# Complete raw-semaphore transformer block: layer norm, RoPE attention with split-bf16 scores, and a top-2 mixture of experts, for 4 x 1024 tokens

A Trainium2 kernel in raw Bass, reviewed for correctness before it was run.

## The reference

~~~python
import numpy as np
import jax
import jax.numpy as jnp
def _softmax(x, axis=-1):
    return jax.nn.softmax(x, axis=axis)
def _gelu(x):
    return jax.nn.gelu(x, approximate=True)
def _silu(x):
    return jax.nn.silu(x)
def _sigmoid(x):
    return jax.nn.sigmoid(x)
def _layernorm(x, axis=-1, eps=1e-05):
    m = jnp.mean(x, axis=axis, keepdims=True)
    v = jnp.var(x, axis=axis, keepdims=True)
    return (x - m) / jnp.sqrt(v + eps)
def _scatter_add(tgt, idx, src, axis=0):
    return tgt.at[idx].add(src)
def _segment_sum(src, seg, n):
    return jax.ops.segment_sum(src, seg, n)
kernel_name = 'mk_prb_d1_jaxref_r8_ddfff2'
def setup_inputs(seed: int=0):
    np.random.seed(seed)
    _w = jnp.asarray
    def _L0_attn_setup():
        import jax, jax.numpy as jnp
        import numpy as np
        D_MODEL = 128
        N_HEADS = 16
        HEAD_DIM = D_MODEL // N_HEADS
        ROPE_BASE = 10000.0
        def _rope(q, k):
            S, Dh = (q.shape[1], q.shape[-1])
            inv_freq = 1.0 / ROPE_BASE ** (jnp.arange(0, Dh, 2, dtype=jnp.float32) / Dh)
            t = jnp.arange(S, dtype=jnp.float32)
            freqs = jnp.outer(t, inv_freq)
            emb = jnp.concatenate([freqs, freqs], axis=-1)
            cos = jnp.cos(emb)[None, :, None, :]
            sin = jnp.sin(emb)[None, :, None, :]
            def rotate_half(v):
                v1, v2 = (v[..., :Dh // 2], v[..., Dh // 2:])
                return jnp.concatenate([-v2, v1], axis=-1)
            return (q * cos + rotate_half(q) * sin, k * cos + rotate_half(k) * sin)
        key = jax.random.key(seed)
        ks = jax.random.split(key, 5)
        B, S = (1, 512)
        scale = 1.0 / np.sqrt(D_MODEL)
        x = jax.random.normal(ks[0], (B, S, D_MODEL), dtype=jnp.float32)
        Wq = jax.random.normal(ks[1], (D_MODEL, D_MODEL), dtype=jnp.float32) * scale
        Wk = jax.random.normal(ks[2], (D_MODEL, D_MODEL), dtype=jnp.float32) * scale
        Wv = jax.random.normal(ks[3], (D_MODEL, D_MODEL), dtype=jnp.float32) * scale
        Wo = jax.random.normal(ks[4], (D_MODEL, D_MODEL), dtype=jnp.float32) * scale
        return {'x': x, 'Wq': Wq, 'Wk': Wk, 'Wv': Wv, 'Wo': Wo}
    _L0_attn_in = _L0_attn_setup()
    def _L0_ffn_setup():
        import jax, jax.numpy as jnp
        import numpy as np
        B, N, C, F, E, K = (2, 256, 128, 512, 8, 2)
        key = jax.random.key(seed)
        k = jax.random.split(key, 6)
        xavier1 = float(np.sqrt(6.0 / (C + F)))
        xavier2 = float(np.sqrt(6.0 / (F + C)))
        return {'x': jax.random.normal(k[0], (B, N, C), dtype=jnp.float32), 'router_w': jax.random.normal(k[1], (E, C), dtype=jnp.float32) * 0.01, 'w1': jax.random.uniform(k[2], (E, F, C), dtype=jnp.float32, minval=-xavier1, maxval=xavier1), 'b1': jnp.zeros((E, F), dtype=jnp.float32), 'w2': jax.random.uniform(k[3], (E, C, F), dtype=jnp.float32, minval=-xavier2, maxval=xavier2), 'b2': jnp.zeros((E, C), dtype=jnp.float32)}
    _L0_ffn_in = _L0_ffn_setup()
    _d = {'L0_attn_x': _L0_attn_in['x'], 'L0_attn_Wq': _L0_attn_in['Wq'], 'L0_attn_Wk': _L0_attn_in['Wk'], 'L0_attn_Wv': _L0_attn_in['Wv'], 'L0_attn_Wo': _L0_attn_in['Wo'], 'L0_ffn_router_w': _L0_ffn_in['router_w'], 'L0_ffn_w1': _L0_ffn_in['w1'], 'L0_ffn_b1': _L0_ffn_in['b1'], 'L0_ffn_w2': _L0_ffn_in['w2'], 'L0_ffn_b2': _L0_ffn_in['b2']}
    _x0 = _d['L0_attn_x']
    _d['L0_attn_x'] = jax.random.normal(jax.random.fold_in(jax.random.key(seed), 1), (4, 1024, 128), dtype=_x0.dtype)
    del _x0
    return _d
def reference(L0_attn_x, L0_attn_Wq, L0_attn_Wk, L0_attn_Wv, L0_attn_Wo, L0_ffn_router_w, L0_ffn_w1, L0_ffn_b1, L0_ffn_w2, L0_ffn_b2):
    def _L0_attn_ref(x, Wq, Wk, Wv, Wo):
        import jax, jax.numpy as jnp
        import numpy as np
        D_MODEL = 128
        N_HEADS = 16
        HEAD_DIM = D_MODEL // N_HEADS
        ROPE_BASE = 10000.0
        def _rope(q, k):
            S, Dh = (q.shape[1], q.shape[-1])
            inv_freq = 1.0 / ROPE_BASE ** (jnp.arange(0, Dh, 2, dtype=jnp.float32) / Dh)
            t = jnp.arange(S, dtype=jnp.float32)
            freqs = jnp.outer(t, inv_freq)
            emb = jnp.concatenate([freqs, freqs], axis=-1)
            cos = jnp.cos(emb)[None, :, None, :]
            sin = jnp.sin(emb)[None, :, None, :]
            def rotate_half(v):
                v1, v2 = (v[..., :Dh // 2], v[..., Dh // 2:])
                return jnp.concatenate([-v2, v1], axis=-1)
            return (q * cos + rotate_half(q) * sin, k * cos + rotate_half(k) * sin)
        B, S, _ = x.shape
        H, Dh = (N_HEADS, HEAD_DIM)
        q = (x @ Wq.T).reshape(B, S, H, Dh)
        k = (x @ Wk.T).reshape(B, S, H, Dh)
        v = (x @ Wv.T).reshape(B, S, H, Dh)
        q, k = _rope(q, k)
        scale = 1.0 / np.sqrt(Dh)
        scores = jnp.einsum('bqhd,bkhd->bhqk', q, k) * scale
        causal = jnp.triu(jnp.ones((S, S), dtype=bool), k=1)
        scores = jnp.where(causal, -jnp.inf, scores)
        attn = jax.nn.softmax(scores, axis=-1)
        out = jnp.einsum('bhqk,bkhd->bqhd', attn, v).reshape(B, S, H * Dh)
        return out @ Wo.T
    def _L0_ffn_ref(x, router_w, w1, b1, w2, b2):
        import jax, jax.numpy as jnp
        import numpy as np
        B, N, C, F, E, K = (2, 256, 128, 512, 8, 2)
        Bb, Nn, Cc = x.shape
        x_flat = x.reshape(-1, Cc)
        logits = jnp.einsum('tc,ec->te', x_flat, router_w)
        probs = jax.nn.softmax(logits, axis=-1)
        top_w, top_idx = jax.lax.top_k(probs, K)
        top_w = top_w / (jnp.sum(top_w, axis=-1, keepdims=True) + 1e-09)
        h = jnp.einsum('tc,efc->tef', x_flat, w1) + b1[None]
        h = jax.nn.relu(h)
        y = jnp.einsum('tef,ecf->tec', h, w2) + b2[None]
        sel = jnp.take_along_axis(y, top_idx[:, :, None], axis=1)
        out = jnp.einsum('tkc,tk->tc', sel, top_w)
        return out.reshape(Bb, Nn, Cc)
    x = L0_attn_x
    xn = _layernorm(x, axis=-1)
    x = x + _L0_attn_ref(xn, L0_attn_Wq, L0_attn_Wk, L0_attn_Wv, L0_attn_Wo) + _L0_ffn_ref(xn, L0_ffn_router_w, L0_ffn_w1, L0_ffn_b1, L0_ffn_w2, L0_ffn_b2)
    return x
_drawn_inputs = setup_inputs
def setup_inputs(seed=0):
    import zlib
    import numpy as np
    out = dict(_drawn_inputs(seed))
    spreads = {'L0_ffn_b1': (0.0, 0.1), 'L0_ffn_b2': (0.0, 0.1)}
    factors = {}
    for name, (base, spread) in spreads.items():
        noise = np.random.default_rng([zlib.crc32(name.encode()), seed]).standard_normal(out[name].shape)
        drawn = base * np.exp(spread * noise) if base else spread * noise
        out[name] = jnp.asarray(drawn.astype(out[name].dtype))
    for name, factor in factors.items():
        out[name] = (out[name] * factor).astype(out[name].dtype)
    return out
~~~

## The kernel

A first version; none has passed the check yet.

The kernel computes x + attention(xn) + MoE(xn) in one five-engine block program with hand-written semaphores. Queries and keys are split into three bf16 parts and stacked into 72 contraction rows. Two further rows subtract the row maximum inside the matmul, so that Exp reads PSUM directly. Attention runs as 16 units of four heads, with the max pass of the next unit interleaved into the current one. The FFN evaluates all experts densely and weights each by its gate; the b2 bias enters through a block-diagonal matmul ahead of the output projection.

~~~python
from contextlib import ExitStack
import concourse.bass as bass
from concourse import mybir
F32 = mybir.dt.float32
BF16 = mybir.dt.bfloat16
ACT = mybir.ActivationFunctionType
ALU = mybir.AluOpType
AX_X = mybir.AxisListType.X
P = 128
B, S, C = 4, 1024, 128
T = S // P
NT = B * T
H, DH = 16, 8
HG = 4
G = H // HG
UNITS = B * G
E, F = 8, 512
FC = F // P
HALF = 512
PARTS = 3
KROWS = PARTS * PARTS * DH
KALL = KROWS + 2
SCALE = DH ** -0.5
BIG = 1e30
EPS = 1e-5
class Steps:
    def __init__(self, eng, sem, base=0):
        self.eng, self.sem, self.base, self.n = eng, sem, base, 0
    def done(self, ins):
        ins.then_inc(self.sem, 1)
        self.n += 1
    def settle(self):
        self.eng.wait_ge(self.sem, self.base + self.n)
def max_items():
    items = [(0, [0, 1, 2, 3], P), (1, [0, 1, 2, 3], 2 * P)]
    items += [(qb, hs, HALF) for qb in (2, 3) for hs in ([0, 1], [2, 3])]
    items += [(qb, [h], 2 * HALF) for qb in range(4, T) for h in range(HG)]
    return items
def attention_steps():
    return [(c, kb, max(0, kb - 4 * c) * P) for c in range(2) for kb in range(4 * c + 4)]
def block_program(nc, x, wq, wqs, wk, wks, wv, wo, router, w1, b1, w2, b2, cos_t, sin_t, consts, out,
                  parts_d, heads_d):
    ctx = ExitStack()
    with ctx:
        def sb(name, shape, dt=F32):
            return ctx.enter_context(nc.sbuf_tensor(name, shape, dt))
        def psum(name, shape):
            return ctx.enter_context(nc.psum_tensor(name, shape, F32))
        def sem(name):
            return ctx.enter_context(nc.semaphore(name))
        ITEMS, STEPS = max_items(), attention_steps()
        NI, NS = len(ITEMS), len(STEPS)
        MI = NI + 1
        W_END = 8
        x_all = sb("x_all", [P, NT, C])
        xn = sb("xn", [P, T, C])
        xc = sb("xc", [P, T, C])
        sq = sb("sq", [P, T, C])
        xnT = sb("xnT", [P, S])
        xnT_all = sb("xnT_all", [P, B * S])
        tq = sb("tq", [P, S])
        tk = sb("tk", [P, S])
        qr = sb("qr", [P, S])
        kr = sb("kr", [P, S])
        qsplit = sb("qsplit", [P, PARTS, S], BF16)
        ksplit = sb("ksplit", [P, PARTS, S], BF16)
        cos_s = sb("cos_s", [P, S])
        sin_s = sb("sin_s", [P, S])
        w_proj = sb("w_proj", [P, 6, C])
        w_router = sb("w_router", [P, E])
        stat = sb("stat", [P, 4, T])
        v_all = sb("v_all", [P, UNITS, T, HG * DH])
        logits = sb("logits", [P, NT, E])
        r_a = sb("r_a", [P, NT, E])
        r_b = sb("r_b", [P, NT, E])
        one1 = sb("one1", [P, NT, E])
        one2 = sb("one2", [P, NT, E])
        gates = sb("gates", [P, NT, E])
        r_s = sb("r_s", [P, 4, NT])
        const_s = sb("const_s", [P, 2 * P + E])
        ident = const_s[:, 0:P]
        em8 = const_s[:, 2 * P:2 * P + E]
        ident_b = sb("ident_b", [P, P], BF16)
        mask_b = sb("mask_b", [P, P], BF16)
        eps_s = sb("eps_s", [P, 1])
        qstk = [sb(f"qstk{i}", [KALL, HG, S], BF16) for i in range(2)]
        kstk = [sb(f"kstk{i}", [KALL, HG, S], BF16) for i in range(2)]
        probs = [sb(f"probs{i}", [P, HG, HALF]) for i in range(3)]
        vst = [sb(f"vst{i}", [P, T, HG, 32]) for i in range(2)]
        oraw = [sb(f"oraw{i}", [P, HALF]) for i in range(2)]
        mx = [sb(f"mx{i}", [P, HG, T]) for i in range(2)]
        mneg = [sb(f"mneg{i}", [P, P], BF16) for i in range(2)]
        mrow = [sb(f"mrow{i}", [2 * HG * T, P], BF16) for i in range(2)]
        w1_s = [sb(f"w1_s{i}", [P, F]) for i in range(2)]
        w2_s = [sb(f"w2_s{i}", [P, FC, C]) for i in range(2)]
        b1_s = sb("b1_s", [P, E, FC])
        hid = sb("hid", [P, FC, HALF])
        b2_blk = sb("b2_blk", [P, NT // 2, C])
        gT = sb("gT", [P, 2, P])
        bank = ctx.enter_context(nc.psum_tensor("bank", [P, 8, HALF], F32))
        pair = [bank[:, 2 * i:2 * i + 2, :].rearrange("p a b -> p (a b)") for i in range(4)]
        st = [bank[:, i, :] for i in range(3)]
        pv = bank[:, 3, :]
        ms = [pair[2], pair[3]]
        names = """x_loaded w_loaded tab_loaded const_loaded ln_step ln_centered ln_squared ln_varsum ln_std xn_ready
        xnT_made xnT_ready q_made qs_made k_made ks_made v_made logits_made v_copied logits_copied
        roped q_first q_rest k_first k_rest q_split k_split q_used qs_used k_used ks_used scratch_written
        consts_ready pool_step rt_step rt_shifted rt_exped gates_ready ones_ready
        scores_made scores_read mneg_ready
        diag_seen scoresT_made probs_made diag_masked probs_used heads_copied v_staged
        ffn_b_loaded hid_made hid_ready y_made y_added gT_made gT_copied
        rec_ready att_ready proj_made out_ready out_stored xnT_kept""".split()
        s = {n: sem(n) for n in names}
        mrow_stored = [sem(f"mrow_stored{i}") for i in range(2)]
        stack_loaded = [sem(f"stack_loaded{i}") for i in range(2)]
        heads_stored = [sem(f"heads_stored{i}") for i in range(2)]
        w1_loaded = [sem(f"w1_loaded{i}") for i in range(2)]
        heads_loaded = [sem(f"heads_loaded{i}") for i in range(2)]
        block = ctx.enter_context(nc.Block())
        LN = 3
        def st_of(n):
            return st[n % 3]
        def item_slots(j):
            lo, hi = j * NI // W_END, (j + 1) * NI // W_END
            return range(lo, hi) if j < W_END else ()
        @block.sync
        def _(sp):
            sp.dma_start(const_s[:], consts).then_inc(s["const_loaded"], 16)
            sp.dma_start(x_all[:, 0:T, :], x[0:S, :].rearrange("(t p) c -> p t c", p=P)).then_inc(s["x_loaded"], 16)
            for n, w in enumerate((wq, wqs, wk, wks, wv, wo)):
                sp.dma_start(w_proj[:, n, :], w).then_inc(s["w_loaded"], 16)
            sp.dma_start(w_router[:], router).then_inc(s["w_loaded"], 16)
            for tab, src in ((cos_s, cos_t), (sin_s, sin_t)):
                for h in range(H):
                    sp.dma_start(tab[h * DH:(h + 1) * DH, :], src).then_inc(s["tab_loaded"], 16)
            sp.wait_ge(s["x_loaded"], 16)
            for b in range(1, B):
                sp.dma_start(x_all[:, b * T:(b + 1) * T, :],
                             x[b * S:(b + 1) * S, :].rearrange("(t p) c -> p t c", p=P)).then_inc(s["x_loaded"], 16)
                sp.wait_ge(s["x_loaded"], 16 * (b + 1))
            sp.dma_start(b1_s[:], b1).then_inc(s["ffn_b_loaded"], 16)
            sp.wait_ge(s["ones_ready"], 1)
            for t in range(NT // 2):
                sp.dma_start(b2_blk[t * E:(t + 1) * E, t, :], b2).then_inc(s["ffn_b_loaded"], 16)
            with sp.Fori(0, B) as b:
                for n, (ready, tile) in enumerate(((s["q_split"], qsplit), (s["k_split"], ksplit))):
                    sp.wait_ge(ready, b + 1)
                    sp.dma_start(parts_d[n, :, bass.ds(b * G, G), :, :].rearrange("a g r s -> (g r) a s"),
                                 tile[:]).then_inc(s["scratch_written"], 16)
            sp.wait_ge(s["scratch_written"], 32 * B)
            def load_stacks(u, par):
                for a in range(PARTS):
                    for r in range(PARTS):
                        at = (a * PARTS + r) * DH
                        for n, stk, part in ((0, qstk[par], a), (1, kstk[par], r)):
                            src = parts_d[n, part, bass.ds(u, 1), :, :]
                            sp.dma_start(stk[at:at + DH, :, :], src.rearrange("o (h d) s -> (o d) h s", d=DH)
                                         ).then_inc(stack_loaded[par], 16)
            def store_max_rows(u, par):
                sp.wait_ge(s["scores_read"], (u + 1) * MI)
                for n in range(2):
                    sp.dma_start(qstk[par][KROWS + n:KROWS + n + 1, :, :].rearrange("o h (t q) -> o (h t) q", q=P),
                                 mrow[par][n * HG * T:(n + 1) * HG * T, :]).then_inc(mrow_stored[par], 16)
            def store_heads(u, c):
                sp.wait_ge(s["heads_copied"], 2 * u + c + 1)
                for h in range(HG):
                    sp.dma_start(heads_d[bass.ds(u, 1), h, :, c * HALF:(c + 1) * HALF].rearrange("u r q -> (u r) q"),
                                 oraw[c][32 * h:32 * h + DH + 1, :]).then_inc(heads_stored[c], 16)
            def unit(i, j, last=False):
                u = 2 * i + j
                nxt = (1 - j)
                if not last:
                    sp.wait_ge(s["scoresT_made"], u * (NS * HG))
                    load_stacks(u + 1, nxt)
                store_heads(u, 0)
                if not last:
                    store_max_rows(u + 1, nxt)
                store_heads(u, 1)
            def load_expert(e):
                sp.dma_start(w1_s[e % 2][:], w1[e]).then_inc(w1_loaded[e % 2], 16)
                sp.dma_start(w2_s[e % 2][:], w2[e]).then_inc(w1_loaded[e % 2], 16)
            load_expert(0)
            load_expert(1)
            load_stacks(0, 0)
            store_max_rows(0, 0)
            unit(0, 0)
            unit(0, 1)
            with sp.Fori(1, UNITS // 2 - 1) as i:
                unit(i, 0)
                unit(i, 1)
            unit(UNITS // 2 - 1, 0)
            unit(UNITS // 2 - 1, 1, last=True)
            for e in range(2, E):
                sp.wait_ge(s["y_made"], B * 2 * (e - 1))
                load_expert(e)
            for b in range(B):
                o, d = (xc, sq)[b % 2], (xn, hid)[b % 2]
                for c in range(2):
                    if b == 0:
                        sp.wait_ge(heads_stored[c], 64 * UNITS)
                if b >= 2:
                    sp.wait_ge(s["proj_made"], b - 1)
                if b == 1:
                    sp.wait_ge(s["y_made"], 2 * B * E)
                for h in range(H):
                    u = b * G + h // HG
                    sp.dma_start(o[h * DH:(h + 1) * DH, :, :].rearrange("p t c -> p (t c)"),
                                 heads_d[u, h % HG, 0:DH, :]).then_inc(heads_loaded[b % 2], 16)
                    dv = d[:, :, :].rearrange("p t c -> p (t c)")
                    sp.dma_start(dv[h * DH:(h + 1) * DH, 0:S],
                                 heads_d[u, h % HG, DH:DH + 1, :].broadcast_to([DH, S])
                                 ).then_inc(heads_loaded[b % 2], 16)
            for b in range(B):
                sp.wait_ge(s["out_ready"], b + 1)
                sp.dma_start(out[b * S:(b + 1) * S, :].rearrange("(t p) c -> p t c", p=P),
                             x_all[:, b * T:(b + 1) * T, :]).then_inc(s["out_stored"], 16)
            sp.wait_ge(s["out_stored"], 16 * B)
        @block.gpsimd
        def _(pool):
            k = Steps(pool, s["pool_step"])
            for i in range(2):
                k.done(pool.memset(kstk[i][64:KALL, :, :], 1.0))
                k.settle()
            k.done(pool.memset(b2_blk[:], 0.0))
            k.settle()
            pool.sem_inc(s["ones_ready"], 1)
            for i in range(2):
                k.done(pool.memset(mneg[i][:], 0.0))
                k.settle()
                k.done(pool.memset(vst[i][:], 0.0))
                k.settle()
                k.done(pool.memset(vst[i][:, :, :, DH:DH + 1], 1.0))
                k.settle()
            k.done(pool.memset(eps_s[:], EPS))
            k.settle()
            pool.wait_ge(s["const_loaded"], 16)
            k.done(pool.tensor_copy(ident_b[:], const_s[:, 0:P]))
            k.settle()
            k.done(pool.tensor_copy(mask_b[:], const_s[:, P:2 * P]))
            k.settle()
            pool.sem_inc(s["consts_ready"], 1)
            with pool.Fori(0, B) as b:
                pool.wait_ge(s["xnT_ready"], b + 1)
                pool.tensor_copy(xnT_all[:, bass.ds(b * S, S)], xnT[:]).then_inc(s["xnT_kept"], 1)
            def stage_v(u, par):
                pool.tensor_copy(vst[par][:, :, :, 0:DH],
                                 v_all[:, bass.ds(u, 1), :, :].rearrange("p o t (h d) -> p (o t) h d", d=DH)
                                 ).then_inc(s["v_staged"], 1)
            def unit(u, par, first, last):
                if not last:
                    if not first:
                        pool.wait_ge(s["probs_used"], u * NS)
                    stage_v(u + 1, 1 - par)
                for n, (c, kb, q0) in enumerate(STEPS):
                    if kb >= 4 * c:
                        pool.wait_ge(s["probs_made"], (u * NS + n + 1) * HG)
                        pool.sem_inc(s["diag_seen"], 1)
                        t = probs[n % 3][:, :, q0:q0 + P]
                        pool.affine_select(out=t, in_=t, compare_op=ALU.is_ge, fill=0.0, base=0,
                                           pattern=[[0, HG], [1, P]], channel_multiplier=-1
                                           ).then_inc(s["diag_masked"], 1)
            pool.wait_ge(s["v_copied"], B)
            stage_v(0, 0)
            unit(0, 0, True, False)
            unit(1, 1, False, False)
            with pool.Fori(1, UNITS // 2 - 1) as i:
                unit(2 * i, 0, False, False)
                unit(2 * i + 1, 1, False, False)
            unit(UNITS - 2, 0, False, False)
            unit(UNITS - 1, 1, False, True)
        @block.scalar
        def _(act):
            act.wait_ge(s["consts_ready"], 1)
            with act.Fori(0, B) as b:
                act.wait_ge(s["ln_centered"], b + 1)
                nc.scalar.activation(sq[:], xc[:], ACT.Square).then_inc(s["ln_squared"], 1)
                act.wait_ge(s["ln_varsum"], b + 1)
                nc.scalar.activation(stat[:, 2, :], stat[:, 1, :], ACT.Sqrt, bias=eps_s[:], scale=1.0 / C
                                     ).then_inc(s["ln_std"], 1)
                act.wait_ge(s["xnT_made"], b + 1)
                act.wait_ge(s["logits_made"], b)
                act.wait_ge(s["xnT_kept"], b)
                nc.scalar.copy(xnT[:], pair[0]).then_inc(s["xnT_ready"], 1)
                act.wait_ge(s["scratch_written"], 32 * b)
                act.wait_ge(s["roped"], 2 * b + 1)
                nc.scalar.copy(qsplit[:, 0, :], qr[:]).then_inc(s["q_first"], 1)
                act.wait_ge(s["roped"], 2 * b + 2)
                nc.scalar.copy(ksplit[:, 0, :], kr[:]).then_inc(s["k_first"], 1)
                act.wait_ge(s["v_made"], b + 1)
                nc.scalar.copy(v_all[:, bass.ds(b * G, G), :, :].rearrange("p g t e -> p t g e"),
                               pair[1].rearrange("p (t g e) -> p t g e", t=T, g=G)).then_inc(s["v_copied"], 1)
                act.wait_ge(s["q_rest"], b + 1)
                nc.scalar.copy(qsplit[:, 1, :], qr[:]).then_inc(s["q_first"], 1)
                act.wait_ge(s["k_rest"], b + 1)
                nc.scalar.copy(ksplit[:, 1, :], kr[:]).then_inc(s["k_first"], 1)
                act.wait_ge(s["logits_made"], b + 1)
                nc.scalar.copy(logits[:, bass.ds(b * T, T), :],
                               pair[2][:, 0:T * E].rearrange("p (t e) -> p t e", e=E)).then_inc(s["logits_copied"], 1)
            act.wait_ge(s["rt_shifted"], 1)
            nc.scalar.activation(r_b[:], r_a[:], ACT.Exp).then_inc(s["rt_exped"], 1)
            def unit(u, lead):
                for n, (c, kb, q0) in enumerate(STEPS):
                    if n >= 3 or not lead:
                        act.wait_ge(s["probs_used"], u * NS + n - 2)
                    for h in range(HG):
                        at = n * HG + h
                        act.wait_ge(s["scoresT_made"], u * (NS * HG) + at + 1)
                        nc.scalar.activation(probs[n % 3][:, h, q0:HALF], st_of(at)[:, 0:HALF - q0], ACT.Exp,
                                             scale=SCALE).then_inc(s["probs_made"], 1)
            unit(0, True)
            with act.Fori(1, UNITS) as u:
                unit(u, False)
            for e in range(E):
                if e == 0:
                    act.wait_ge(s["ffn_b_loaded"], 16 * (1 + NT // 2))
                with act.Fori(0, NT // 4) as i:
                    n = e * (NT // 4) + i
                    act.wait_ge(s["y_made"], n)
                    for f in range(FC):
                        act.wait_ge(s["hid_made"], n * FC + f + 1)
                        nc.scalar.activation(hid[:, f, :], bank[:, f, :], ACT.Relu, bias=b1_s[:, e, f:f + 1]
                                             ).then_inc(s["hid_ready"], 1)
        @block.vector
        def _(dve):
            v = nc.vector
            dve.wait_ge(s["tab_loaded"], 16 * 2 * H)
            with dve.Fori(0, B) as b:
                k = Steps(dve, s["ln_step"], b * LN)
                xb = x_all[:, bass.ds(b * T, T), :]
                dve.wait_ge(s["x_loaded"], 16 * (b + 1))
                k.settle()
                k.done(v.reduce_sum(stat[:, 0, :], xb, AX_X))
                k.settle()
                k.done(v.tensor_scalar(stat[:, 3, :], stat[:, 0, :], 1.0 / C, None, ALU.mult))
                k.settle()
                v.tensor_tensor(xc[:], xb, stat[:, 3, :].unsqueeze(2).broadcast_to([P, T, C]), ALU.subtract
                                ).then_inc(s["ln_centered"], 1)
                dve.wait_ge(s["ln_squared"], b + 1)
                v.reduce_sum(stat[:, 1, :], sq[:], AX_X).then_inc(s["ln_varsum"], 1)
                dve.wait_ge(s["ln_std"], b + 1)
                k.done(v.reciprocal(stat[:, 3, :], stat[:, 2, :]))
                k.settle()
                dve.wait_ge(s["ln_centered"], b + 1)
                dve.wait_ge(s["xnT_made"], b)
                v.tensor_tensor(xn[:], xc[:], stat[:, 3, :].unsqueeze(2).broadcast_to([P, T, C]), ALU.mult
                                ).then_inc(s["xn_ready"], 1)
                for made, mades, used, useds, ps, pss, t, r in (
                        ("q_made", "qs_made", "q_used", "qs_used", pair[1], pair[2], tq, qr),
                        ("k_made", "ks_made", "k_used", "ks_used", pair[3], pair[0], tk, kr)):
                    dve.wait_ge(s[made], b + 1)
                    dve.wait_ge(s["q_split" if t is tq else "k_split"], b)
                    v.tensor_tensor(t[:], ps, cos_s[:], ALU.mult).then_inc(s[used], 1)
                    dve.wait_ge(s[mades], b + 1)
                    v.tensor_tensor(r[:], pss, sin_s[:], ALU.mult).then_inc(s[useds], 1)
                    dve.wait_ge(s[used], b + 1)
                    dve.wait_ge(s[useds], b + 1)
                    v.tensor_tensor(r[:], r[:], t[:], ALU.add).then_inc(s["roped"], 1)
                for first, rest, split, r, parts, n in (("q_first", "q_rest", "q_split", qr, qsplit, 1),
                                                        ("k_first", "k_rest", "k_split", kr, ksplit, 2)):
                    dve.wait_ge(s["roped"], 2 * b + n)
                    dve.wait_ge(s[first], 2 * b + 1)
                    v.tensor_tensor(r[:], r[:], parts[:, 0, :], ALU.subtract).then_inc(s[rest], 1)
                for first, rest, split, r, parts in (("q_first", "q_rest", "q_split", qr, qsplit),
                                                     ("k_first", "k_rest", "k_split", kr, ksplit)):
                    dve.wait_ge(s[first], 2 * b + 2)
                    dve.wait_ge(s[rest], b + 1)
                    v.tensor_tensor(parts[:, 2, :], r[:], parts[:, 1, :], ALU.subtract).then_inc(s[split], 1)
                assert k.n == LN
            k = Steps(dve, s["rt_step"])
            def wide(col):
                return r_s[:, col, :].unsqueeze(2).broadcast_to([P, NT, E])
            em = em8.unsqueeze(1).broadcast_to([P, NT, E])
            dve.wait_ge(s["logits_copied"], B)
            k.done(v.reduce_max(r_s[:, 0, :], logits[:], AX_X))
            k.settle()
            v.tensor_tensor(r_a[:], logits[:], wide(0), ALU.subtract).then_inc(s["rt_shifted"], 1)
            dve.wait_ge(s["rt_exped"], 1)
            k.done(v.reduce_sum(r_s[:, 1, :], r_b[:], AX_X))
            k.settle()
            k.done(v.reciprocal(r_s[:, 0, :], r_s[:, 1, :]))
            k.settle()
            k.done(v.tensor_tensor(r_b[:], r_b[:], wide(0), ALU.mult))
            for col, one in ((2, one1), (3, one2)):
                k.settle()
                k.done(v.reduce_max(r_s[:, col, :], r_b[:], AX_X))
                k.settle()
                k.done(v.tensor_tensor(r_a[:], r_b[:], wide(col), ALU.is_equal))
                k.settle()
                k.done(v.tensor_tensor(r_a[:], r_a[:], em, ALU.mult))
                k.settle()
                k.done(v.tensor_reduce(r_s[:, 1, :], r_a[:], AX_X, ALU.min))
                k.settle()
                k.done(v.tensor_tensor(one[:], em, wide(1), ALU.is_equal))
                if col == 2:
                    k.settle()
                    k.done(v.scalar_tensor_tensor(r_b[:], one[:], -2.0, r_b[:], ALU.mult, ALU.add))
            k.settle()
            k.done(v.scalar_tensor_tensor(r_s[:, 0, :], r_s[:, 2, :], 1e-9, r_s[:, 3, :], ALU.add, ALU.add))
            k.settle()
            k.done(v.reciprocal(r_s[:, 1, :], r_s[:, 0, :]))
            for col in (2, 3):
                k.settle()
                k.done(v.tensor_tensor(r_s[:, col, :], r_s[:, col, :], r_s[:, 1, :], ALU.mult))
            k.settle()
            k.done(v.tensor_tensor(gates[:], one1[:], wide(2), ALU.mult))
            k.done(v.tensor_tensor(r_b[:], one2[:], wide(3), ALU.mult))
            k.settle()
            v.tensor_tensor(gates[:], gates[:], r_b[:], ALU.add).then_inc(s["gates_ready"], 1)
            dve.wait_ge(s["consts_ready"], 1)
            def read_item(u, par, n):
                qb, hs, step = ITEMS[n]
                w = (qb + 1) * P
                at = ms[(par * MI + n) % 2]
                dve.wait_ge(s["scores_made"], u * MI + n + 1)
                src = at[:, 0:w] if len(hs) == 1 else at[:, 0:len(hs) * step].rearrange(
                    "p (h w) -> p h w", w=step)[:, :, 0:w]
                v.reduce_max(mx[par][:, hs[0]:hs[-1] + 1, qb], src, AX_X).then_inc(s["scores_read"], 1)
            def split_max(u, par):
                dve.wait_ge(s["scores_read"], u * MI + NI)
                m = mx[par][:].rearrange("p h t -> p (h t)")
                w = HG * T
                v.tensor_scalar(mneg[par][:, 0:w], m, -1.0, None, ALU.mult).then_inc(s["mneg_ready"], 1)
                dve.wait_ge(s["mneg_ready"], 2 * u + 1)
                v.scalar_tensor_tensor(mneg[par][:, w:2 * w], m, -1.0, mneg[par][:, 0:w], ALU.mult, ALU.subtract
                                       ).then_inc(s["mneg_ready"], 1)
            def copy_rows(u, par, seen):
                dve.wait_ge(s["scores_made"], u * MI + MI)
                if seen:
                    dve.wait_ge(mrow_stored[par], 16 * u if par == 0 else 16 * (u - 1))
                src = ms[(par * MI + NI) % 2][0:2 * HG * T, 0:P // 2].bitcast(BF16)
                dve.wait_ge(s["mneg_ready"], 2 * u + 2)
                v.tensor_copy(mrow[par][:], src).then_inc(s["scores_read"], 1)
            def heads_out(u, c, first):
                dve.wait_ge(s["probs_used"], u * NS + (4, NS)[c])
                if not first:
                    dve.wait_ge(heads_stored[c], 64 * u)
                v.tensor_copy(oraw[c][:], pv).then_inc(s["heads_copied"], 1)
            def unit(u, par, first, last):
                for j in range(NS):
                    if not last:
                        for n in item_slots(j):
                            read_item(u + 1, 1 - par, n)
                        if j == W_END - 1:
                            split_max(u + 1, 1 - par)
                        if j == W_END:
                            copy_rows(u + 1, 1 - par, not (first and par == 0))
                    if j == 3:
                        heads_out(u, 0, first and par == 0)
                    if j == NS - 1:
                        heads_out(u, 1, first and par == 0)
            for n in range(NI):
                read_item(0, 0, n)
            split_max(0, 0)
            copy_rows(0, 0, False)
            unit(0, 0, True, False)
            unit(1, 1, True, False)
            with dve.Fori(1, UNITS // 2 - 1) as i:
                unit(2 * i, 0, False, False)
                unit(2 * i + 1, 1, False, False)
            unit(UNITS - 2, 0, False, False)
            unit(UNITS - 1, 1, False, True)
            for e in range(E):
                with dve.Fori(0, NT // 4) as i:
                    n = e * (NT // 4) + i
                    dve.wait_ge(s["y_made"], n + 1)
                    dve.wait_ge(s["y_added"], n * 4)
                    for t in range(4):
                        xt = x_all[:, bass.ds(i * 4 + t, 1), :].rearrange("p o c -> p (o c)")
                        v.scalar_tensor_tensor(xt, bank[:, 4, t * C:(t + 1) * C],
                                               gates[:, bass.ds(i * 4 + t, 1), e], xt, ALU.mult, ALU.add
                                               ).then_inc(s["y_added"], 1)
            dve.wait_ge(s["gT_made"], 1)
            v.tensor_copy(gT[:].rearrange("p a b -> p (a b)"), bank[:, 5, 0:2 * P]).then_inc(s["gT_copied"], 1)
            for b in range(B):
                o, d = (xc, sq)[b % 2], (xn, hid)[b % 2]
                o2 = o[:].rearrange("p t c -> p (t c)")
                d2 = d[:].rearrange("p t c -> p (t c)")[:, 0:S]
                dve.wait_ge(heads_loaded[b % 2], 16 * 2 * H * (b // 2 + 1))
                v.reciprocal(d2, d2).then_inc(s["rec_ready"], 1)
                dve.wait_ge(s["rec_ready"], b + 1)
                v.tensor_tensor(o2, o2, d2, ALU.mult).then_inc(s["att_ready"], 1)
                dve.wait_ge(s["proj_made"], b + 1)
                if b == 0:
                    dve.wait_ge(s["y_added"], NT * E)
                xt = x_all[:, b * T:(b + 1) * T, :].rearrange("p t c -> p (t c)")
                v.tensor_tensor(xt, pair[b % 2], xt, ALU.add).then_inc(s["out_ready"], 1)
        @block.tensor
        def _(pe):
            mm = nc.tensor.matmul
            pe.wait_ge(s["const_loaded"], 16)
            pe.wait_ge(s["w_loaded"], 16 * 7)
            with pe.Fori(0, B) as b:
                pe.wait_ge(s["xn_ready"], b + 1)
                pe.wait_ge(s["ks_used"], b)
                for t in range(T):
                    last = nc.tensor.transpose(pair[0][:, t * P:(t + 1) * P], xn[:, t, :], ident)
                last.then_inc(s["xnT_made"], 1)
                pe.wait_ge(s["xnT_ready"], b + 1)
                for w, ps, made, free in ((0, 1, "q_made", "v_copied"), (1, 2, "qs_made", "logits_copied"),
                                          (2, 3, "k_made", "k_used"), (3, 0, "ks_made", None)):
                    if free:
                        pe.wait_ge(s[free], b)
                    for c in range(2):
                        last = mm(pair[ps][:, c * HALF:(c + 1) * HALF], w_proj[:, w, :],
                                  xnT[:, c * HALF:(c + 1) * HALF], start=True, stop=True)
                    last.then_inc(s[made], 1)
                pe.wait_ge(s["q_used"], b + 1)
                for t in range(T):
                    last = mm(pair[1][:, t * C:(t + 1) * C], xnT[:, t * P:(t + 1) * P], w_proj[:, 4, :],
                              start=True, stop=True)
                last.then_inc(s["v_made"], 1)
                pe.wait_ge(s["qs_used"], b + 1)
                for t in range(T):
                    last = mm(pair[2][:, t * E:(t + 1) * E], xnT[:, t * P:(t + 1) * P], w_router[:],
                              start=True, stop=True)
                last.then_inc(s["logits_made"], 1)
            def score_item(u, par, n):
                qb, hs, step = ITEMS[n]
                w = (qb + 1) * P
                at = ms[(par * MI + n) % 2]
                if not (isinstance(u, int) and u * MI + n < 2):
                    pe.wait_ge(s["scores_read"], u * MI + n - 1)
                for i, h in enumerate(hs):
                    lhsT = qstk[par][0:KROWS, h, qb * P:(qb + 1) * P]
                    for k0 in range(0, w, HALF):
                        k1 = min(w, k0 + HALF)
                        mm(at[:, i * step + k0:i * step + k1], lhsT, kstk[par][0:KROWS, h, k0:k1],
                           start=True, stop=k1 < w)
                    last = mm(at[:, i * step + qb * P:i * step + w], ident_b[:], mask_b[:], start=False, stop=True)
                last.then_inc(s["scores_made"], 1)
            def turn_max(u, par):
                pe.wait_ge(s["mneg_ready"], 2 * u + 2)
                pe.wait_ge(s["scores_read"], u * MI + NI - 1)
                nc.tensor.transpose(ms[(par * MI + NI) % 2][:, 0:P // 2].bitcast(BF16), mneg[par][:],
                                    ident_b[:]).then_inc(s["scores_made"], 1)
            def scores(u, par, n, first):
                c, kb, q0 = STEPS[n]
                for h in range(HG):
                    at = n * HG + h
                    if not (first and at < 3):
                        pe.wait_ge(s["probs_made"], u * (NS * HG) + at - 2)
                    mm(st_of(at)[:, 0:HALF - q0], kstk[par][:, h, kb * P:(kb + 1) * P],
                       qstk[par][:, h, c * HALF + q0:(c + 1) * HALF], start=True, stop=True
                       ).then_inc(s["scoresT_made"], 1)
            def products(u, par, n, first):
                c, kb, q0 = STEPS[n]
                if n == 0:
                    pe.wait_ge(s["v_staged"], u + 1)
                if kb == 0 and not (first and c == 0):
                    pe.wait_ge(s["heads_copied"], 2 * u + c)
                pe.wait_ge(s["probs_made"], u * (NS * HG) + (n + 1) * HG)
                if kb >= 4 * c:
                    pe.wait_ge(s["diag_masked"], u * 8 + c * 4 + (kb - 4 * c) + 1)
                for h in range(HG):
                    last = mm(pv[32 * h:32 * h + 32, q0:HALF], vst[par][:, kb, h, :], probs[n % 3][:, h, q0:HALF],
                              start=kb == 0, stop=kb == 4 * c + 3)
                last.then_inc(s["probs_used"], 1)
                if kb == 4 * c + 3:
                    return True
            LEAD = 2
            def unit(u, par, first, last):
                for j in range(NS):
                    if j < NS - LEAD:
                        scores(u, par, j + LEAD, False)
                    elif not last:
                        if j == NS - LEAD:
                            pe.wait_ge(mrow_stored[1 - par], mrow_count(u + 1, 1 - par))
                        scores(u + 1, 1 - par, j + LEAD - NS, False)
                    if not last:
                        if j == 0:
                            pe.wait_ge(stack_loaded[1 - par], stack_count(u + 1, 1 - par))
                        for n in item_slots(j):
                            score_item(u + 1, 1 - par, n)
                        if j == W_END:
                            turn_max(u + 1, 1 - par)
                    products(u, par, j, first)
            def mrow_count(u, par):
                return 16 * (u + 2) if par == 0 else 16 * (u + 1)
            def stack_count(u, par):
                n = 16 * 2 * PARTS * PARTS // 2
                return n * (u + 2) if par == 0 else n * (u + 1)
            pe.wait_ge(s["v_copied"], B)
            pe.wait_ge(s["logits_copied"], B)
            pe.wait_ge(s["k_used"], B)
            pe.wait_ge(s["ks_used"], B)
            pe.wait_ge(s["consts_ready"], 1)
            pe.wait_ge(stack_loaded[0], stack_count(0, 0))
            for n in range(NI):
                score_item(0, 0, n)
            turn_max(0, 0)
            pe.wait_ge(mrow_stored[0], mrow_count(0, 0))
            for n in range(LEAD):
                scores(0, 0, n, True)
            unit(0, 0, True, False)
            unit(1, 1, False, False)
            with pe.Fori(1, UNITS // 2 - 1) as i:
                unit(2 * i, 0, False, False)
                unit(2 * i + 1, 1, False, False)
            unit(UNITS - 2, 0, False, False)
            unit(UNITS - 1, 1, False, True)
            pe.wait_ge(s["heads_copied"], 2 * UNITS)
            for e in range(E):
                pe.wait_ge(w1_loaded[e % 2], 32 * (e // 2 + 1))
                with pe.Fori(0, NT // 4) as i:
                    n = e * (NT // 4) + i
                    for f in range(FC):
                        mm(bank[:, f, :], w1_s[e % 2][:, f * P:(f + 1) * P], xnT_all[:, bass.ds(i * HALF, HALF)],
                           start=True, stop=True).then_inc(s["hid_made"], 1)
                    pe.wait_ge(s["hid_ready"], (n + 1) * FC)
                    pe.wait_ge(s["y_added"], n * 4)
                    for t in range(4):
                        for f in range(FC):
                            last = mm(bank[:, 4, t * C:(t + 1) * C], hid[:, f, t * P:(t + 1) * P],
                                      w2_s[e % 2][:, f, :], start=f == 0, stop=f == FC - 1)
                    last.then_inc(s["y_made"], 1)
            pe.wait_ge(s["gates_ready"], 1)
            pe.wait_ge(s["ffn_b_loaded"], 16 * (1 + NT // 2))
            for a in range(2):
                last = nc.tensor.transpose(bank[:, 5, a * P:(a + 1) * P],
                                           gates[:, a * NT // 2:(a + 1) * NT // 2, :].rearrange("p t e -> p (t e)"),
                                           ident)
            last.then_inc(s["gT_made"], 1)
            pe.wait_ge(s["gT_copied"], 1)
            for b in range(B):
                o = (xc, sq)[b % 2][:].rearrange("p t c -> p (t c)")
                pe.wait_ge(s["att_ready"], b + 1)
                if b >= 2:
                    pe.wait_ge(s["out_ready"], b - 1)
                for t0 in range(0, T, 4):
                    ps = pair[b % 2][:, t0 * C:(t0 + 4) * C]
                    bt = (b % 2) * T + t0
                    mm(ps, gT[:, b // 2, :], b2_blk[:, bt:bt + 4, :].rearrange("p t c -> p (t c)"),
                       start=True, stop=False)
                    for t in range(4):
                        last = mm(ps[:, t * C:(t + 1) * C], o[:, (t0 + t) * P:(t0 + t + 1) * P], w_proj[:, 5, :],
                                  start=False, stop=t == 3)
                last.then_inc(s["proj_made"], 1)
def kernel(L0_attn_x, L0_attn_Wq, L0_attn_Wk, L0_attn_Wv, L0_attn_Wo, L0_ffn_router_w, L0_ffn_w1, L0_ffn_b1,
           L0_ffn_w2, L0_ffn_b2):
    import numpy as np
    import concourse.bacc as bacc
    from concourse.bass_utils import run_bass_kernel_spmd
    swap = [h * DH + (d + DH // 2) % DH for h in range(H) for d in range(DH)]
    lay = np.ascontiguousarray
    wq, wk, wv, wo = (np.asarray(w) for w in (L0_attn_Wq, L0_attn_Wk, L0_attn_Wv, L0_attn_Wo))
    inv_freq = (1.0 / np.float32(10000.0) ** (np.arange(0, DH, 2, dtype=np.float32) / DH)).astype(np.float32)
    angle = np.outer(np.arange(S, dtype=np.float32), inv_freq).astype(np.float32)
    angle = np.concatenate([angle, angle], axis=1).T
    sign = np.where(np.arange(DH) < DH // 2, -1.0, 1.0)[:, None]
    consts = np.zeros((P, 2 * P + E), np.float32)
    consts[:, 0:P] = np.eye(P)
    consts[:, P:2 * P] = np.triu(np.full((P, P), -BIG), k=1)
    consts[:, 2 * P:] = np.arange(E) - E
    arrays = {
        "x": lay(np.asarray(L0_attn_x).reshape(B * S, C)),
        "wq": lay(wq.T), "wqs": lay(wq[swap].T), "wk": lay(wk.T), "wks": lay(wk[swap].T),
        "wv": lay(wv.T), "wo": lay(wo.T),
        "router": lay(np.asarray(L0_ffn_router_w).T),
        "w1": lay(np.asarray(L0_ffn_w1).transpose(0, 2, 1)),
        "b1": lay(np.asarray(L0_ffn_b1).reshape(E, FC, P).transpose(2, 0, 1)),
        "w2": lay(np.asarray(L0_ffn_w2).transpose(0, 2, 1).reshape(E, FC, P, C).transpose(0, 2, 1, 3)),
        "b2": lay(np.asarray(L0_ffn_b2)),
        "cos_t": lay(np.cos(angle).astype(np.float32)),
        "sin_t": lay((np.sin(angle) * sign).astype(np.float32)),
        "consts": consts,
    }
    nc = bacc.Bacc("TRN2", target_bir_lowering=False, num_devices=1)
    args = [nc.dram_tensor(f"in_{n}", a.shape, mybir.dt.from_np(a.dtype), kind="ExternalInput").ap()
            for n, a in arrays.items()]
    args.append(nc.dram_tensor("out_0", (B * S, C), F32, kind="ExternalOutput").ap())
    args.append(nc.dram_tensor("parts_d", (2, PARTS, UNITS, HG * DH, S), BF16, kind="Internal").ap())
    args.append(nc.dram_tensor("heads_d", (UNITS, HG, DH + 1, S), F32, kind="Internal").ap())
    block_program(nc, *args)
    r = run_bass_kernel_spmd(nc, [{f"in_{n}": a for n, a in arrays.items()}], core_ids=[0])
    return r.results[0]["out_0"].reshape(B, S, C)
~~~

## The check

The check is the build for the chip, then a run in the instruction-level simulator with its race detector on. The run must end, and the outputs must be finite and agree with the reference within bounds. The ways it can end:

A. it passes
B. a data race: two accesses to the same memory (SBUF, PSUM or DRAM) that nothing orders, a PSUM bank conflict among them
C. a semaphore race: a wait that different increments can meet, or an increment or clear that is not ordered with a wait and can change what the wait sees
D. deadlock or hang: instructions wait on each other for ever, whether the build finds the cycle, the simulator stops, or the run times out
E. NaN or inf turns up in an output or on the way
F. wrong values: finite, but they differ from the reference by more than the check allows
G. a read of memory that was never written or still holds another tile's data, or an access out of bounds
H. the build refuses the kernel: no space, an operand or instruction that the hardware rules do not allow, or a check of the builder such as low-precision accumulation
I. the chip stops the program with an error

## The review, before the run

**PSUM ownership.** All eight banks form one tensor.
- In the projection loop, pair[1] goes q, then DVE, then v, then ACT. It is guarded by `q_used` and `v_copied`; pair[2] has the same chain with `qs_used` and `logits_copied`.
- pair[0] is rewritten by ks only after `xnT_ready`, and by the next transposes after `ks_used`. Safe.
- In attention, st uses banks 0-2, pv bank 3 and ms banks 4-7. There are 48 score tiles per unit, divisible by 3, and the wait `u * (NS * HG) + at - 2` covers tile at-3.
- MI = 23 is odd, so `(par * MI + n) % 2` continues the two-buffer ring across units. `u * MI + n - 1` covers item n-2.
- pv restarts only after `heads_copied`. The four heads lie in four quadrants, so their `start` flags do not clear each other.

**Counts.**
- A stack load is 18 DMAs, or 288; `stack_count` gives 288 for u = 0 and 1, and 576 for u = 2 and 3.
- Max rows add 32 per unit, matching `mrow_count`. Heads add 64 per unit and half, matching `64 * u`.
- `ffn_b_loaded` reaches 16*17 = 272. `heads_loaded` gains 512 per batch. `y_added` ends at 256 = NT*E.
- Every DMA total that is waited on, except in DVE's waits on `x_loaded`, equals everything issued so far, so no partial completion can satisfy it; for `x_loaded`, SP itself waits for each load before it issues the next.

**Reuse in flight.**
- `load_stacks(u + 1)` waits for `scoresT_made` at 48u, so unit u-1 has finished with that parity.
- probs is a ring of three, and 12 steps divide by 3. ACT waits for `u * NS + n - 2`, and PE waits for `diag_masked` before each diagonal product.
- vst waits for `probs_used` at u*NS. mrow and oraw wait for their stores.
- xc, xn, sq and hid are reused for the heads behind `heads_stored`, `y_made` = 64 and `proj_made`.
- xnT_all has the thinnest guard. ACT waits for `xnT_kept` only up to 3, so the last Pool copy has no direct waiter. PE later waits for `v_staged` and `diag_masked`, increments of later Pool instructions. Each Q7 core is FIFO, so these imply that the copy is done.
- gates is read by DVE much later, behind many waits on later DVE results.

**Deadlock.** PE at `scores(j+2)` needs ACT in step j+2, which needs products(j-1), already issued. At the unit boundary, step 1 needs products(10), issued at j = 10. SP's order (stacks, heads 0, max rows, heads 1) matches what PE needs at j = 0 and j = 10. DVE reaches `heads_out(0)` before PE needs it at step 4.

**Initialisation and indices.**
- mneg columns 64-127, the vst padding and b2_blk are zeroed; kstk rows 72-73 hold 1.0.
- All 32 mx columns are written. probs is read only from q0 onward.
- The RoPE swap and sign, the w1/w2/b1 layouts and the block-diagonal b2 tile index check out.

**Numerics.** Nine bf16 products give nearly fp32 scores. The mask is a finite -1e30 and appears only in the max pass. Unmasked diagonal scores exceed the max by a modest amount, so Exp stays finite before `affine_select` zeroes them. Equal gates resolve to the lowest index, as top_k does.

**Space.** The SBUF tensors add up to about 210,530 bytes per partition. The Trainium skill's "SBUF — State Buffer" page puts about 208 KiB (212,992) as usable, so it fits with little to spare.

**Least trust.** The operand forms the builder must accept:
- `pv[32 * h:32 * h + 32, q0:HALF]` reaches output partition 96 with no explicit tile position. The skill's "TensorE: Matmul & The Clock Gate" page allows 0/32/64/96.
- The max-row DMA pairs a `[1, 32, 128]` destination with a `[32, 128]` source, equal only in element count.
- `"o (h d) s -> (o d) h s"` and `"u r q -> (u r) q"` merge a size-1 dimension whose stride does not match.

No line shown refutes these forms, and the rest closes.

A 0.52, B 0.11, C 0.04, D 0.04, E 0.02, F 0.04, G 0.03, H 0.18, I 0.02

Forecast: A.

## The result

The version passed the check.

## Why

The pass shows that the build accepted the kernel, that the run ended without a reported race, and that the outputs were finite and agreed with the reference. No earlier try and no run with a part left out is shown. The explanations below come from reading the code, and every slip named is not run.

**Max-pass ring across units.** NI = 22 and MI = 23. The buffer is `ms[(par * MI + n) % 2]`, which equals the global item number modulo 2, so it keeps alternating when a new unit starts. PE waits for `u * MI + n - 1` reads, which covers the item two back. With plain `n % 2`, the last tile of one unit (n = 22) and the first of the next would share ms[0]. That wait alone would not cover the last tile's read. In this code PE's earlier wait on `mrow_stored` would still cover it, because SP stores the rows only after `scores_read` has counted that read.

**Score ring.** `st_of(at)` restarts at zero in each unit. This is sound because a unit has 12 × 4 = 48 tiles, a multiple of 3. The wait `u * (NS * HG) + at - 2` requires that the tile three back has been read. One count fewer would let PE write a bank while ACT reads it.

**Diagonal blocks.** Pool masks probs in place after `probs_made`. PE waits for `diag_masked` at `u * 8 + c * 4 + (kb - 4 * c) + 1`, and there are eight masked steps per unit. ACT refills the buffer only after `probs_used`. Without the `diag_masked` wait, PE could read future keys, or read while Pool writes.

**Accumulation in shared banks.** A start flag clears the written-bits of a whole bank in the quadrants it touches.
- In pv, the four heads sit in four quadrants. The first step of each half has q0 = 0, so it covers all 512 columns.
- In the FFN, bank 4 holds four token groups. The loop has t outside f, so each group is complete before the next `start=f == 0`. With the loops exchanged, the starts for t = 1 to 3 would clear the bits of earlier groups, and their second terms would overwrite.
- In the projection, the b2 matmul starts all 512 columns and the four Wo products use `start=False`. A start on those products would lose the bias.
- In the max pass, each head's mask product follows its scores directly, before the next head's start.

**DMA counts.** The totals waited on for stacks, max rows and heads match everything issued up to that point: 288 per stack load, 32 per unit of max rows, 64 per unit and half of heads. `load_stacks(u + 1)` waits for 48u transposed scores, which means that unit u-1 has finished with that pair of stacks.

**xnT_all.** PE has no direct wait for the last Pool copy. PE does wait for `v_staged`, raised by later Pool instructions. Each Q7 core takes its instructions in order, and an instruction completes only when all eight cores have finished. A later completion therefore implies the copy.

**Numerics.** The row maximum is only a bf16 pair. Its rounding error is the same for every key of a query, so it cancels between the numerator and the denominator carried by the ones column. Nine part products keep the scores close to fp32.

**Space and operand forms.** The SBUF tensors sum to about 210,500 bytes per partition, and the builder found room. It also accepted output partition 96, the size-1 dimension merges, and the max-row DMA with unlike shapes. The max-row values landed well enough for the outputs to agree.

The evidence does not settle the error margin, or which waits are redundant. Nor does it show whether the detector accepted xnT_all for the reason given.

## On a chip

The pass leaves open the timing on a chip. The Trainium skill's "ScalarE: Activation LUTs" page gives Sqrt, used here for the layer-norm deviation, a loose table budget, and reports measured Exp errors up to 165 ULP. Nothing shown measures this kernel on a chip.

## The review in hindsight

The forecast was right. The deciding step was counting each ring and each DMA total over all trips: 48 tiles on three banks, an odd MI on two buffers, 288, 32 and 64 per transfer group. The remaining risk was then left with the builder, with "No line shown refutes these forms". It did not turn "least trust" into a claimed refusal, and the build accepted all three forms.

The handling of xnT_all was also sound. The review found the missing direct wait and followed the order through later Pool increments before calling it safe.

There is one real gap. Start flags were checked only for pv ("The four heads lie in four quadrants"). Bank 4 in the FFN, the projection's bias-first group and the masked max-pass items also share banks between groups. They were not mentioned, although a wrong loop order in the first two would give finite wrong values on a chip. The loop order and the flags in the code were enough to close them.

The numerics paragraph also left out why a two-part bf16 maximum is harmless: the error is common to a whole softmax row. The SBUF sum of 210,530 is 30 bytes above the raw total of 210,500, which changes nothing.

## What to carry to other kernels

When a ring of buffers is indexed inside an unrolled unit, check that the index continues across units, either by divisibility or by an explicit offset, and check the wait against the same global count. When several accumulation groups share a PSUM bank and quadrant, read the loop order together with the start flags, because a start clears the written-bits of the whole bank in those quadrants. Where a consumer has no direct wait, look, before calling a race, for a later compute instruction on the producer's in-order engine queue whose completion it does wait for. A later DMA's completion, or an increment on a sequencer-only instruction, gives no such order unless the producer's engine has first waited for that work or drained, as Pool's `k.settle()` does here before `sem_inc`.
